# A change to a kernel

A Trainium2 kernel in raw Bass. Each change is traced through the code before it is run; then its result is given, and at the end why.

## The inputs

From the reference program:

~~~python
kernel_name = 'mk_xattn_seq_d2_seqx_r2_5af85a'
~~~

The reference program's inputs, by name, type and shape:

~~~text
x: float32 [16, 256, 512]
ctx_1024: float32 [16, 256, 512]
L0_xattn_ln1_g: float32 [512]
L0_xattn_ln1_b: float32 [512]
L0_xattn_ln2_g: float32 [512]
L0_xattn_ln2_b: float32 [512]
L0_xattn_ln3_g: float32 [512]
L0_xattn_ln3_b: float32 [512]
L0_xattn_a1_wq: float32 [512, 512]
L0_xattn_a1_wk: float32 [512, 512]
L0_xattn_a1_wv: float32 [512, 512]
L0_xattn_a1_wo: float32 [512, 512]
L0_xattn_a1_bo: float32 [512]
L0_xattn_a2_wq: float32 [512, 512]
L0_xattn_a2_wk: float32 [512, 512]
L0_xattn_a2_wv: float32 [512, 512]
L0_xattn_a2_wo: float32 [512, 512]
L0_xattn_a2_bo: float32 [512]
L0_xattn_ff_w1: float32 [512, 4096]
L0_xattn_ff_b1: float32 [4096]
L0_xattn_ff_w2: float32 [2048, 512]
L0_xattn_ff_b2: float32 [512]
L0_xattn_d_q1: float32 [1]
L0_xattn_d_k1: float32 [1]
L0_xattn_d_v1: float32 [1]
L0_xattn_d_w1: float32 [1]
L0_xattn_d_q2: float32 [1]
L0_xattn_d_k2: float32 [1]
L0_xattn_d_v2: float32 [1]
L0_xattn_d_w2: float32 [1]
L1_xattn_ln1_w: float32 [512]
L1_xattn_ln1_b: float32 [512]
L1_xattn_ln2_w: float32 [512]
L1_xattn_ln2_b: float32 [512]
L1_xattn_Wq: float32 [512, 512]
L1_xattn_bq: float32 [512]
L1_xattn_Wk: float32 [512, 512]
L1_xattn_bk: float32 [512]
L1_xattn_Wv: float32 [512, 512]
L1_xattn_bv: float32 [512]
~~~

## The kernel

This version passes the check below. Parts that the changes do not touch are left out, as marked.

~~~python
from contextlib import ExitStack
import concourse.bass as bass
from concourse import mybir
P = 128
ALU = mybir.AluOpType
ACT = mybir.ActivationFunctionType
F32 = mybir.dt.float32
BF16 = mybir.dt.bfloat16
F32R = mybir.dt.float32r
AX_X = mybir.AxisListType.X
B, TOK, D = 16, 256, 512
TT = TOK // P
KC = D // P
H0, DH0 = 16, 32
H1, DH1 = 8, 64
FF = 2048
FC = FF // P
GROUPS = H0 // 2
EPS = 1e-5
SCALE0 = DH0 ** -0.5
SCALE1 = DH1 ** -0.5
ROUND = 12582912.0
QMIN, QMAX, WMAX = -128.0, 127.0, 255.0
NAMES = ["x", "ctx_1024"] + ["L0_xattn_" + n for n in (
# ... lines 25 to 28 left out
def build(nc, t, out):
    ctx = ExitStack()
    def sb(stack, name, shape, dt=F32):
        return stack.enter_context(nc.sbuf_tensor(name, shape, dt))
    def ps(stack, name, shape, dt=F32):
        return stack.enter_context(nc.psum_tensor(name, shape, dt))
    def sem(name):
        return ctx.enter_context(nc.semaphore(name))
    with ctx:
# ... lines 38 to 40 left out
        mid = nc.dram_tensor("mid_dram", (B, P, TT, D), F32).ap()
# ... lines 42 to 71 left out
            def load(dst, src):
                sp.dma_start(dst, src).then_inc(consts_loaded, 16)
                n_consts[0] += 16
# ... lines 75 to 81 left out
        N_CONSTS = 16 * (len(cols) + 1 + 4 + 8)
        def w_view(w):
            return w.rearrange("(k p) n -> p k n", p=P)
        def ln_sems(tag):
            return {k: sem(f"{tag}_{k}") for k in ("bn_stats_done", "moments_done", "vare_done", "rstd_done",
                                                   "xhat_done")}
        def ln_stats(dve, s, src, n):
            for j in range(TT):
                nc.vector.bn_stats(bn[:, j, :], src[:, j, :]).then_inc(s["bn_stats_done"], 1)
            dve.wait_ge(s["bn_stats_done"], TT * (n + 1))
            nc.vector.memset(spacer[:], 0.0)
            for j in range(TT):
                nc.vector.bn_aggr(mv[:, j, :], bn[:, j, :]).then_inc(s["moments_done"], 1)
        def ln_rstd(pool, s, n):
            pool.wait_ge(s["moments_done"], TT * (n + 1))
            nc.gpsimd.tensor_tensor(vare[:], mv[:, :, 1], eps[:], ALU.add).then_inc(s["vare_done"], 1)
            pool.wait_ge(s["vare_done"], n + 1)
            nc.gpsimd.tensor_tensor(rstd[:], vare[:], neghalf[:], ALU.pow).then_inc(s["rstd_done"], 1)
        def ln_xhat(dve, s, src, dst, n):
            dve.wait_ge(s["rstd_done"], n + 1)
            for j in range(TT):
                nc.vector.tensor_scalar(dst[:, j, :], src[:, j, :], mv[:, j, 0:1], rstd[:, j:j + 1],
                                        ALU.subtract, ALU.mult).then_inc(s["xhat_done"], 1)
        def transpose_chunks(bank, src, j):
            for c in range(2):
                for tt in range(TT):
                    k = 2 * j + c
                    last = nc.tensor.transpose(bank[:, c * TOK + tt * P:c * TOK + (tt + 1) * P],
                                               src[:, tt, k * P:(k + 1) * P], ident[:])
            return last
        def by_channel(bank, w, xT, j):
            for c in range(2):
                m = 2 * j + c
                for k in range(KC):
                    last = nc.tensor.matmul(bank[:, c * TOK:(c + 1) * TOK], w[:, k, m * P:(m + 1) * P], xT[:, k, :],
                                            start=(k == 0), stop=(k == KC - 1))
            return last
        def by_token(bank, w, xT, j):
            for k in range(KC):
                last = nc.tensor.matmul(bank[:], xT[:, k, j * P:(j + 1) * P], w[:, k, :],
                                        start=(k == 0), stop=(k == KC - 1))
            return last
        def split_matmul(acc, lhs, rhs, start, stop):
            for i, (l, r) in enumerate(((0, 0), (0, 1), (1, 0))):
                last = nc.tensor.matmul(acc, lhs(l), rhs(r), start=(start and i == 0), stop=(stop and i == 2))
            return last
# ... lines 128 to 134 left out
        def by_token_split(bank, w, xT, j):
            for k in range(KC):
                last = split_matmul(bank[:], lambda l: xT[:, l, k, j * P:(j + 1) * P], lambda r: w[:, r, k, :],
                                    k == 0, k == KC - 1)
            return last
        def affine_act(dst, bank, j, g, b, done):
            for c in range(2):
                k = 2 * j + c
                last = nc.scalar.activation(dst[:, k, :], bank[:, c * TOK:(c + 1) * TOK], ACT.Identity,
                                            bias=b[:, k:k + 1], scale=g[:, k:k + 1])
            last.then_inc(done, 1)
        def affine_dve(dst, bank, j, g, b, done):
            for c in range(2):
                k = 2 * j + c
                last = nc.vector.tensor_scalar(dst[:, k, :], bank[:, c * TOK:(c + 1) * TOK], g[:, k:k + 1],
                                               b[:, k:k + 1], ALU.mult, ALU.add)
            last.then_inc(done, 1)
        PHASE2_FILLS = {0: [("q1", 0)], 1: [("q1", 1)], 2: [("k1", 0)], 3: [("k1", 1)], 4: [("o1", 0)],
                        5: [("o1", 1)], 6: [("v1", 0)], 7: [("ctxT", 0), ("ctxT", 1), ("v1", 1)]}
        PHASE1_FILLS = {0: [("h2T", 0), ("h2T", 1), ("k2", 0)], 1: [("q2", 0)], 2: [("q2", 1)], 3: [("k2", 1)],
                        4: [("o2", 0)], 5: [("o2", 1)], 6: [("v2", 0)], 7: [("hT", 0), ("hT", 1), ("v2", 1)]}
        def without(fills, *names):
            return {g: [f for f in fs if f[0] not in names] for g, fs in fills.items()}
        def listed(*phases):
            return [f for fills in phases for g in range(GROUPS) for f in fills.get(g, [])]
        def both(*names):
            return [(n, j) for n in names for j in range(2)]
        FIRST_FILLS = without(PHASE1_FILLS, "o2")
        ORDER = {
            "first": both("hT@0", "q1@0", "k1@0", "v1@0", "ctxT", "o1", "hT@1", "q1@1", "k1@1", "v1@1")
            + listed(FIRST_FILLS),
            "loop": listed(PHASE2_FILLS, PHASE1_FILLS),
            "peeled": listed(PHASE2_FILLS, without(PHASE1_FILLS, "hT")),
            "last": listed({4: [("o1", 0)], 5: [("o1", 1)], 7: both("ctxT")}) + both("o2")
            + listed(without(PHASE1_FILLS, "hT", "o2")) + both("o2@15"),
        }
        ROUNDS = B - 3
        def bank_of(stage, name, j):
            return 1 - j if name == "q2" else j
        def fills_of(stage, bank):
            return [f for f in ORDER[stage] if bank_of(stage, *f) == bank]
        def before(stage, b, name, j):
            bank = bank_of(stage, name, j)
            n = fills_of(stage, bank).index((name, j))
            if stage != "first":
                n += len(fills_of("first", bank))
                n += len(fills_of("loop", bank)) * (b if stage == "loop" else ROUNDS)
            if stage == "last":
                n += len(fills_of("peeled", bank))
            return n
        QUANTISED = ("q1", "k1", "v1", "q2", "k2", "v2")
        def kind_of(name):
            return name.split("@")[0]
        def quantised_before(stage, b, name, j):
            def those(s):
                return [f for f in ORDER[s] if kind_of(f[0]) in QUANTISED]
            n = those(stage).index((name, j))
            if stage != "first":
                n += len(those("first")) + len(those("loop")) * (b if stage == "loop" else ROUNDS)
            if stage == "last":
                n += len(those("peeled"))
            return n
        class Phase:
            def __init__(self, a, n, stage, b, fills, q_at, v_at, o_fill=None):
                self.a, self.n, self.stage, self.b, self.fills = a, n, stage, b, fills
                self.q_at, self.v_at, self.o_fill = q_at, v_at, o_fill
            def group(self, g):
                return GROUPS * self.n + g
            def steps(self, g):
                return self.fills.get(g, [])
        def at(stage, b, name, j):
            return (stage, b, name, j)
        def phase2(stage, b, n, fills, o_stage=None):
            if stage == "loop":
                base = 18 + 12 * b
            elif stage == "peeled":
                base = 18 + 12 * ROUNDS
            else:
                base = 18 + 12 * (ROUNDS + 1) + (6 if b == B - 1 else 0)
            return Phase(1, n, stage, b, fills, (base - 4, base - 2), base,
                         (stage, b, "o2" if isinstance(b, int) and b == B - 1 else "o1", 1))
        def phase1(stage, b, n, fills):
            base = 18 + 12 * (b if stage == "loop" else ROUNDS)
            return Phase(0, n, stage, b, fills, (base + 3, base + 4), base + 6, (stage, b, "o2", 1))
        TURNED = ("hT", "h2T", "ctxT")
        def turned_before(stage, b, name, j, kinds=TURNED):
            def those(s, fills=None):
                return [f[0] for f in (ORDER[s] if fills is None else fills)
                        if f[1] == 0 and kind_of(f[0]) in TURNED]
            n = 0
            if stage != "first":
                n += len(those("first")) + len(those("loop")) * (b if stage == "loop" else ROUNDS)
            if stage == "last":
                n += len(those("peeled"))
            here = those(stage, ORDER[stage][:ORDER[stage].index((name, j))])
            while here and kind_of(here[-1]) not in kinds:
                here.pop()
            return n + len(here)
        WEIGHTS = ("a1_wq", "a1_wk", "a1_wv", "a2_wk", "a2_wq", "a2_wv")
        W_CHUNKS = len(WEIGHTS) * KC
        STAGES = 2 * TT
        FIRST_CHUNKS = 3 * KC
        P_A = Phase(0, 0, "first", 0, {7: both("ctxT")}, (3, 4), 6)
        P_B = Phase(0, 1, "first", -1, FIRST_FILLS, (9, 10), 12, ("first", 0, "o1", 1))
        P_Y = phase2("last", B - 2, 30, {4: [("o1", 0)], 5: [("o1", 1)], 7: both("ctxT")})
        P_Z = phase2("last", B - 1, 31, {})
        def round_phases(stage, b):
            two_ = phase2(stage, b, 2 * b + 2, PHASE2_FILLS)
            fills = PHASE1_FILLS if stage == "loop" else without(PHASE1_FILLS, "hT")
            one_ = phase1(stage, b, 2 * b + 3, fills)
            if stage == "loop":
                prev = Phase(0, 2 * b + 1, "loop", b - 1, PHASE1_FILLS, None, 18 + 12 * b - 6, one_.o_fill)
            else:
                prev = phase1("loop", b - 1, 2 * b + 1, PHASE1_FILLS)
            return prev, two_, one_
        with ExitStack() as one:
            rows.update({n: sb(one, "r_" + n, [P, D]) for n in ("a1_bo", "a2_bo")})
# ... lines 252 to 259 left out
            turned = sb(one, "turned", [P, KC, TOK])
            hT = sb(one, "hT", [P, 2, KC, TOK], F32R)
            ctxT = sb(one, "ctxT", [P, 2, KC, TOK], F32R)
            oT = sb(one, "oT", [P, KC, TOK])
            qT = [sb(one, f"qT{i}", [P, KC, TOK], BF16) for i in range(2)]
# ... lines 265 to 278 left out
            S = [ps(one, f"S{i}", [P, 2, 2, TOK]) for i in range(2)]
            T = ps(one, "T", [P, 2, TT, TOK], BF16)
            O = ps(one, "O", [P, 2, TOK])
            PJ = [ps(one, f"PJ{i}", [P, 512]) for i in range(2)]
# ... lines 283 to 310 left out
            def stage_of(c):
                i = c % STAGES
                return (x1 if i < TT else x2)[:, i % TT, :]
            def act_weight_high(act, c):
                act.wait_ge(w_staged[c % STAGES], 16 * (c // STAGES + 1))
                nc.scalar.copy(w1[WEIGHTS[c // KC]][:, 0, c % KC, :], stage_of(c)).then_inc(w_high_done, 1)
            def dve_weight_low(dve, c):
                dve.wait_ge(w_high_done, c + 1)
                w = w1[WEIGHTS[c // KC]]
                nc.vector.tensor_tensor(w[:, 1, c % KC, :], stage_of(c), w[:, 0, c % KC, :],
                                        ALU.subtract).then_inc(w_low_done, 1)
            def chunks_beside(g):
                n = -(-(W_CHUNKS - FIRST_CHUNKS) // GROUPS)
                return range(FIRST_CHUNKS + n * g, min(FIRST_CHUNKS + n * (g + 1), W_CHUNKS))
            def wait_filled(eng, where):
                eng.wait_ge(pj_filled[bank_of(where[0], *where[2:])], before(*where) + 1)
            def wait_emptied(eng, where):
                eng.wait_ge(pj_emptied[bank_of(where[0], *where[2:])], before(*where) + 1)
            def ln_x1(b):
                return 2 * b + 2 if not (isinstance(b, int) and b == B - 1) else 2 * b + 1
            def ln_x(b):
                return 2 * b - 1
            def wait_weight(pe, name):
                pe.wait_ge(w_low_done, KC * (WEIGHTS.index(name) + 1))
            def pe_fill(pe, where):
# ... lines 336 to 363 left out
                else:
                    from_ctx = kind in ("k2", "v2")
                    pe.wait_ge(turned_low_done, 2 * turned_before(*where, ("ctxT",) if from_ctx else ("hT", "h2T")))
                    w = "a" + kind[1] + "_w" + kind[0]
                    if stage == "first":
# ... lines 369 to 372 left out
            def pe_scores(pe, ph, g):
                pe.wait_ge(quantised, ph.q_at[g // (GROUPS // 2)])
                if not (isinstance(ph.n, int) and ph.n == 0 and g < 2):
                    pe.wait_ge(exp_done, 4 * (ph.group(g) - 1))
# ... lines 377 to 395 left out
            def pe_pv(pe, ph, g):
# ... lines 397 to 399 left out
                if g % (GROUPS // 2) == 0 and not (isinstance(ph.n, int) and ph.n == 0 and g == 0):
                    pe.wait_ge(oT_done, 2 * ph.n + g // (GROUPS // 2))
                for i in range(2):
                    h = 2 * g + i
# ... lines 404 to 430 left out
            def pe_drain(pe, ph):
                for g in range(3):
                    if g < 2:
                        pe_transpose_probs(pe, ph, g + GROUPS - 2)
                    pe_pv(pe, ph, g + GROUPS - 3)
# ... lines 436 to 445 left out
            def parts_of(where):
                return ctxT if kind_of(where[2]) == "ctxT" else hT
# ... lines 448 to 471 left out
            def act_pT(act, ph, g):
                n = ph.group(g)
                act.wait_ge(prob_transposed, n + 1)
                if not (isinstance(n, int) and n < 2):
                    act.wait_ge(pv_done, n - 1)
                nc.scalar.copy(pT[:, g % 2], T[:]).then_inc(pT_done, 1)
            def act_oT(act, ph, half):
                act.wait_ge(pv_done, ph.group((half + 1) * GROUPS // 2))
                if half == 0 and ph.o_fill:
                    wait_filled(act, ph.o_fill)
                nc.scalar.activation(oT[:, 2 * half:2 * half + 2, :], O[:], ACT.Copy,
                                     scale=wv_scale[:, ph.a:ph.a + 1]).then_inc(oT_done, 1)
            def late(ph, prev, g):
                p, s = (ph, g - 1) if g else (prev, GROUPS - 1)
                if p is None:
                    return []
                return [at(p.stage, p.b, n, j) for n, j in p.steps(s) if kind_of(n) not in ("hT", "h2T", "ctxT")]
            def transposed(ph, g, j):
                return [at(ph.stage, ph.b, n, i) for n, i in ph.steps(g)
                        if kind_of(n) in ("hT", "h2T", "ctxT") and i == j]
            def act_phase(act, ph, prev):
                for g in range(GROUPS):
                    if ph is P_A:
                        for c in chunks_beside(g):
                            act_weight_high(act, c)
                    for where in late(ph, prev, g):
                        if kind_of(where[2]) in QUANTISED:
                            act_shift(act, where)
                    if g == 7:
# ... lines 501 to 504 left out
                        act_transposed(act, where)
                    act_exp(act, ph, g)
                    if g >= 2:
                        act_pT(act, ph, g - 2)
                    elif prev:
                        act_pT(act, prev, g + GROUPS - 2)
            def act_drain(act, ph):
                for where in late(None, ph, 0):
                    act_shift(act, where)
                for g in range(2):
                    act_pT(act, ph, g + GROUPS - 2)
                act_oT(act, ph, 1)
            def dve_quantise(dve, where):
                stage, b, name, j = where
                n = quantised_before(*where)
                bank = bank_of(stage, name, j)
                wait_emptied(dve, where)
                nc.vector.tensor_scalar(shifted[:, bank, :], shifted[:, bank, :], ROUND + QMAX, ROUND + QMIN,
                                        ALU.min, ALU.max).then_inc(clipped, 1)
                dst = DEST[kind_of(name)]
                dst = dst[:, j, :] if name[0] == "v" else dst[:, 2 * j:2 * j + 2, :].rearrange("p c n -> p (c n)")
                dve.wait_ge(clipped, n + 1)
                nc.vector.tensor_scalar(dst, shifted[:, bank, :], ROUND, None, ALU.subtract).then_inc(quantised, 1)
            def dve_transposed(dve, where):
                stage, b, name, j = where
                n = turned_before(stage, b, name, 0)
                wait_filled(dve, where)
                if kind_of(name) == "ctxT":
                    nc.vector.tensor_copy(turned[:, 2:4, :], PJ[1][:].rearrange("p (c n) -> p c n", c=2)).then_inc(
                        pj_emptied[1], 1)
                else:
                    i = "2" if kind_of(name) == "h2T" else "1"
                    affine_dve(turned, PJ[1], 1, cols[f"ln{i}_g"], cols[f"ln{i}_b"], pj_emptied[1])
                wait_emptied(dve, where)
                parts = parts_of(where)
                nc.vector.tensor_copy(parts[:, 0, 2:4, :], turned[:, 2:4, :]).then_inc(turned_high_done, 1)
                dve.wait_ge(turned_high_done, 2 * (n + 1))
                nc.vector.tensor_tensor(parts[:, 1, 2:4, :], turned[:, 2:4, :], parts[:, 0, 2:4, :],
                                        ALU.subtract).then_inc(turned_low_done, 1)
            def dve_max(dve, ph, g):
                dve.wait_ge(scores_done, ph.group(g) + 1)
                nc.vector.tensor_reduce(negmax[:, g % 2, :], S[g % 2][:].rearrange("p i q n -> p (i q) n"), AX_X,
                                        ALU.max, negate=True).then_inc(max_done, 1)
            def dve_probs(dve, ph, g):
                n = ph.group(g)
                s = g % 2
                dve.wait_ge(dsum_done, n + 1)
                nc.vector.reciprocal(rsum[:, s, :], dsum[:, s, :]).then_inc(rsum_done, 1)
                dve.wait_ge(rsum_done, n + 1)
                for i in range(4):
                    nc.vector.tensor_scalar(e[:, s, i, :], e[:, s, i, :], rsum[:, s, i:i + 1], WMAX, ALU.mult,
                                            ALU.min).then_inc(prob_scaled, 1)
                dve.wait_ge(prob_scaled, 4 * (n + 1))
                if not (isinstance(n, int) and n < 2):
                    dve.wait_ge(prob_transposed, n - 1)
                nc.vector.tensor_scalar(pq[:, s], e[:, s], ROUND, ROUND, ALU.add,
                                        ALU.subtract).then_inc(prob_quantised, 1)
            def dve_residual(dve, where):
                stage, b, name, j = where
                seq = {"first": 0, "last": B - 1 if name in ("o1", "o2@15") else B - 2}.get(
                    stage, b + 1 if name == "o1" else b)
                wait_filled(dve, where)
                if name == "o1":
                    if j == 0:
                        dve.wait_ge(x_bo_done, seq + 1)
                        if stage != "first":
                            dve.wait_ge(x1_bo_done, seq)
                    src, dst = x_bo, x1
                else:
                    if j == 0:
                        dve.wait_ge(x1_bo_done, seq + 1)
                    src, dst = x2, x2
                nc.vector.tensor_tensor(dst[:, j, :], PJ[j][:], src[:, j, :], ALU.add).then_inc(pj_emptied[j], 1)
            def dve_ln_x1(dve, stage, b, m):
                for j in range(TT):
                    wait_emptied(dve, (stage, b, "o1", j))
                ln_stats(dve, ln, x1, m)
            def dve_phase(dve, ph, prev, nxt):
                for g in range(GROUPS):
                    if ph is P_A:
                        for c in chunks_beside(g):
                            dve_weight_low(dve, c)
                    if g + 1 < GROUPS:
                        dve_max(dve, ph, g + 1)
                    elif nxt:
                        dve_max(dve, nxt, 0)
                    for where in transposed(ph, g, 1):
                        dve_transposed(dve, where)
                    if g:
                        dve_probs(dve, ph, g - 1)
                    elif prev:
                        dve_probs(dve, prev, GROUPS - 1)
                    for where in late(ph, prev, g):
                        (dve_quantise if kind_of(where[2]) in QUANTISED else dve_residual)(dve, where)
                    if ("o1", 1) in ph.steps(5):
                        if g == 6:
                            dve_ln_x1(dve, ph.stage, ph.b, ln_x1(ph.b + 1))
                        if g == 7:
                            ln_xhat(dve, ln, x1, xhat, ln_x1(ph.b + 1))
                    if ("hT", 1) in ph.steps(7):
                        if g == 3:
                            dve.wait_ge(x_loaded, 16 * (ph.b + 4))
                            ln_stats(dve, ln, x_in, ln_x(ph.b + 3))
                        if g == 5:
                            ln_xhat(dve, ln, x_in, xhat, ln_x(ph.b + 3))
            def dve_drain(dve, ph):
                dve_probs(dve, ph, GROUPS - 1)
                for where in late(None, ph, 0):
                    dve_quantise(dve, where)
            def pool_bias(pool, ph, g):
                pool.wait_ge(max_done, ph.group(g) + 1)
                nc.gpsimd.tensor_tensor(bias[:, g % 2, :], negmax[:, g % 2, :], qk_scale4[:, ph.a, :],
                                        ALU.mult).then_inc(bias_done, 1)
            def pool_dsum(pool, ph, g):
                pool.wait_ge(exp_done, 4 * (ph.group(g) + 1))
                nc.gpsimd.tensor_tensor(dsum[:, g % 2, :], sums[:, g % 2, :], delta_w4[:, ph.a, :],
                                        ALU.mult).then_inc(dsum_done, 1)
            def pool_x_bo(pool, b):
                pool.wait_ge(x_loaded, 16 * (b + 1))
                for j in range(TT):
                    ins = nc.gpsimd.tensor_tensor(x_bo[:, j, :], x_in[:, j, :], rows["a1_bo"][:], ALU.add)
                ins.then_inc(x_bo_done, 1)
            def pool_x1_bo(pool, b):
                pool.wait_ge(x2_stored, 16 * b + 1)
                for j in range(TT):
                    ins = nc.gpsimd.tensor_tensor(x2[:, j, :], x1[:, j, :], rows["a2_bo"][:], ALU.add)
                ins.then_inc(x1_bo_done, 1)
            def pool_turned_low(pool, where):
                n = turned_before(*where)
                pool.wait_ge(turned_high_done, 2 * (n + 1))
                parts = parts_of(where)
                nc.gpsimd.tensor_tensor(parts[:, 1, 0:2, :], turned[:, 0:2, :], parts[:, 0, 0:2, :],
                                        ALU.subtract).then_inc(turned_low_done, 1)
            def pool_phase(pool, ph, nxt):
                for g in range(GROUPS):
                    if g + 1 < GROUPS:
                        pool_bias(pool, ph, g + 1)
                    elif nxt:
                        pool_bias(pool, nxt, 0)
                    for where in transposed(ph, g, 0):
                        pool_turned_low(pool, where)
                    if ph.a == 1 and g == 2 and ("o1", 1) in ph.steps(5):
                        pool_x1_bo(pool, ph.b)
                    pool_dsum(pool, ph, g)
                    if g == 6 and ("o1", 1) in ph.steps(5):
                        ln_rstd(pool, ln, ln_x1(ph.b + 1))
                        if ph.stage != "last":
                            for j in range(TT):
                                wait_emptied(pool, (ph.stage, ph.b, "o1", j))
                            pool_x_bo(pool, ph.b + 2)
                    if g == 3 and ("hT", 1) in ph.steps(7):
                        ln_rstd(pool, ln, ln_x(ph.b + 3))
            DELTA = {"q1": 0, "k1": 1, "v1": 2, "q2": 4, "k2": 5, "v2": 6}
            DEST = {"q1": qT[0], "k1": kT[0], "v1": vQ[0], "q2": qT[1], "k2": kT[1], "v2": vQ[1]}
            HEAVY0 = [("first", 0, n, j) for n in ("q1@0", "k1@0", "v1@0") for j in range(2)]
            HEAVY1 = [("first", 0, n, j) for n in ("q1@1", "k1@1", "v1@1") for j in range(2)]
            TAIL = [("last", B - 2, n, j) for g in range(GROUPS)
                    for n, j in without(PHASE1_FILLS, "hT", "o2").get(g, [])]
            with nc.Block() as block:
                @block.sync
                def _(sp):
                    sp.dma_start(x_in[:], x_v[0]).then_inc(x_loaded, 16)
                    load_consts(sp)
# ... lines 668 to 679 left out
                    sp.dma_start(x_in[:], x_v[1]).then_inc(x_loaded, 16)
                    wait_filled(sp, ("first", 0, "ctxT", 1))
                    sp.dma_start(ctx_in[:], ctx_v[1]).then_inc(ctx_loaded, 16)
                    sp.wait_ge(ln["xhat_done"], 2 * TT)
                    sp.wait_ge(x_bo_done, 2)
                    sp.dma_start(x_in[:], x_v[2]).then_inc(x_loaded, 16)
                    def store(stage, b, name="o2"):
                        for j in range(TT):
                            wait_emptied(sp, (stage, b, name, j))
                        sp.dma_start(mid[B - 1 if name == "o2@15" else b], x2[:]).then_inc(x2_stored, 16)
                    with sp.Fori(0, ROUNDS) as b:
                        sp.wait_ge(x_bo_done, b + 3)
                        sp.dma_start(x_in[:], x_v[b + 3]).then_inc(x_loaded, 16)
                        wait_filled(sp, ("loop", b, "ctxT", 1))
                        sp.dma_start(ctx_in[:], ctx_v[b + 2]).then_inc(ctx_loaded, 16)
                        store("loop", b)
                    wait_filled(sp, ("peeled", ROUNDS, "ctxT", 1))
                    sp.dma_start(ctx_in[:], ctx_v[B - 1]).then_inc(ctx_loaded, 16)
                    store("peeled", ROUNDS)
# ... lines 699 to 702 left out
                def _(pool):
# ... lines 704 to 719 left out
                    for j in range(TT):
                        wait_emptied(pool, ("first", 0, "o1", j))
                    pool_x_bo(pool, 1)
                    pool_turned_low(pool, ("first", 0, "hT@1", 0))
# ... lines 724 to 839 left out
                def _(pe):
# ... lines 841 to 857 left out
                    pe.wait_ge(wo_loaded[1], 16)
                    with pe.Fori(0, ROUNDS) as b:
                        prev, two_, one_ = round_phases("loop", b)
                        pe_phase(pe, two_, prev, one_)
                        pe_phase(pe, one_, two_, phase2("loop", b + 1, 2 * b + 4, {}))
                    prev, two_, one_ = round_phases("peeled", ROUNDS)
                    pe_phase(pe, two_, prev, one_)
                    pe_phase(pe, one_, two_, P_Y)
                    pe_phase(pe, P_Y, one_, None)
                    pe_drain(pe, P_Y)
                    for j in range(2):
                        pe_fill(pe, ("last", B - 2, "o2", j))
                    for where in TAIL:
                        pe_fill(pe, where)
                    pe_scores(pe, P_Z, 0)
                    pe_phase(pe, P_Z, None, None)
                    pe_drain(pe, P_Z)
                    for j in range(2):
                        pe_fill(pe, ("last", B - 2, "o2@15", j))
        HC = FC // 2
        with ExitStack() as both_halves:
            w2 = {n: sb(both_halves, "w_" + n, [P, KC, D]) for n in ("Wq", "Wk", "Wv")}
            part = nc.dram_tensor("part_dram", (B, P, TT, D), F32).ap()
            late_w_loaded = sem("late_w_loaded")
            for half in range(2):
              attends = half == 1
              tag = "AB"[half]
              with ExitStack() as two:
                up = sb(two, "up" + tag, [P, HC, 2, KC, 2, P], F32R)
                down = sb(two, "down" + tag, [P, HC, 2, D], F32R)
                stage = sb(two, "stage" + tag, [P, 3, 1024])
                stage_up = stage[:, 0:2, :].rearrange("p s (g k n) -> p s g k n", g=2, k=KC)
                stage_down = stage[:, 2, :].rearrange("p (s d) -> p s d", s=2)
                e4 = stage[:, 0, :].rearrange("p (s t n) -> p s t n", s=2, t=TT)
                p4T = stage[:, 1, :].rearrange("p (s t n) -> p s t n", s=2, t=TT)
                res = stage[:, 2, :].rearrange("p (t d) -> p t d", t=TT)
                y_in = sb(two, "y_in" + tag, [P, TT, D])
                base = sb(two, "base" + tag, [P, TT, D])
                x3 = sb(two, "x3" + tag, [P, TT, D])
                xhatB = sb(two, "xhatB" + tag, [P, TT, D])
                h3T = sb(two, "h3T" + tag, [P, KC, TOK])
                h3_parts = sb(two, "h3_parts" + tag, [P, 2, KC, TOK], F32R)
                gate = sb(two, "gate" + tag, [P, 2, TOK])
                mid_act = sb(two, "mid_act" + tag, [P, 2, TOK])
                mid_parts = sb(two, "mid_parts" + tag, [P, 2, 2, TOK], F32R)
                if attends:
                    kv_in = sb(two, "kv_in", [P, TT, D])
                    x3_bv = sb(two, "x3_bv", [P, TT, D])
                    xhatA = sb(two, "xhatA", [P, TT, D])
                    cT = sb(two, "cT", [P, KC, TOK])
                    h4T = sb(two, "h4T", [P, KC, TOK])
                    q4T = sb(two, "q4T", [P, KC, TOK])
                    k4T = sb(two, "k4T", [P, KC, TOK])
                    v4 = sb(two, "v4", [P, TT, D])
                    negmax4 = sb(two, "negmax4", [P, 2, TT])
                    sums4 = sb(two, "sums4", [P, TT, H1])
                    rsum4 = sb(two, "rsum4", [P, TT, H1])
                AG = [ps(two, f"AG{i}{tag}", [P, 512]) for i in range(2)]
                Y = [ps(two, f"Y{i}{tag}", [P, 512]) for i in range(2)]
                XT = [ps(two, f"XT{i}{tag}", [P, 512]) for i in range(2)]
# ... lines 918 to 951 left out
                STATS_AT, TURN_AT = (4, None) if attends else (3, 6)
                BASE_UNIT = 16 if attends else 1
                FILLS = (0, 1, 2, 3) + (("k", "v", "q") if attends else ())
                def fill2(b, name):
                    return len(FILLS) * b + FILLS.index(name)
                LNS = ("cT", "h3T'", "h4T") if attends else ("h3T'",)
                def ln_no(b, name, last=False):
                    if name == "h3T":
                        return 0
                    return 1 + len(LNS) * b + LNS.index(name) - (1 if last and name == "h4T" else 0)
                def pe_turn(pe, b, name, j, last=False):
                    n = ln_no(b, name, last)
                    pe.wait_ge(xt_emptied[j], n)
                    pe.wait_ge(ln4["xhat_done"], TT * (n + 1))
                    transpose_chunks(XT[j], xhatB if name in ("h3T", "h3T'") else xhatA, j).then_inc(xt_filled[j], 1)
                def pe_project(pe, b, name, j, last=False):
                    pe.wait_ge(ag_emptied[j], fill2(b, name))
                    for i in range(2):
                        pe.wait_ge(xt_emptied[i], ln_no(b, "h4T" if name == "q" else "cT", last) + 1)
                    if name == "v":
                        ins = by_token(AG[j], w2["Wv"], cT, j)
                    else:
                        ins = by_channel(AG[j], w2["W" + name], h4T if name == "q" else cT, j)
                    ins.then_inc(ag_filled[j], 1)
# ... lines 976 to 985 left out
                def pe_down(pe, b, f):
                    pe.wait_ge(mid_low_done, HC * b + f + 1)
                    if f == 0:
                        pe.wait_ge(x3_done, TT * b)
                    for tt in range(TT):
                        ins = split_matmul(Y[tt][:], lambda l: mid_parts[:, f % 2, l, tt * P:(tt + 1) * P],
                                           lambda r: down[:, f, r, :], f == 0, f == HC - 1)
                    ins.then_inc(down_done, 1)
                def pe_scores4(pe, b, h):
# ... lines 995 to 1004 left out
                    ins.then_inc(scores4_done, 1)
                def pe_transpose4(pe, b, h):
                    n = H1 * b + h
                    pe.wait_ge(exp4_done, TT * (n + 1))
                    if h >= 1:
                        pe.wait_ge(p4T_done, n)
                    for qt in range(TT):
                        for kc in range(TT):
                            ins = nc.tensor.transpose(T4[:, kc, qt * P:(qt + 1) * P],
                                                      e4[:, h % 2, qt, kc * P:(kc + 1) * P], ident[:])
                    ins.then_inc(probs4_transposed, 1)
                def pe_pv4(pe, b, h):
                    n = H1 * b + h
                    pe.wait_ge(p4T_done, n + 1)
                    for qt in range(TT):
                        for kc in range(TT):
                            ins = nc.tensor.matmul(O4[qt][:, h * DH1:(h + 1) * DH1],
                                                   p4T[:, h % 2, kc, qt * P:(qt + 1) * P],
                                                   v4[:, kc, h * DH1:(h + 1) * DH1], start=(kc == 0),
                                                   stop=(kc == TT - 1))
                    ins.then_inc(pv4_done, 1)
                def q_ready(b):
                    return fill2(b, "q") + 1
                def pe_sequence2(pe, b, attend=attends, last=False):
                    pe.wait_ge(h3_low_done, 2 * (b + 1))
                    for f in range(HC):
                        if f == TURN_AT and not attends and not last:
                            for j in range(2):
                                pe_turn(pe, b, "h3T'", j)
                        pe_up(pe, b, f)
                        if attend:
                            pe_scores4(pe, b - 1, f)
                            if f >= 1:
                                pe_transpose4(pe, b - 1, f - 1)
                        if f >= 1:
                            pe_down(pe, b, f - 1)
                        if attend and f >= 2:
                            pe_pv4(pe, b - 1, f - 2)
                    if attend:
                        pe_transpose4(pe, b - 1, H1 - 1)
                        pe_pv4(pe, b - 1, H1 - 2)
                    pe_down(pe, b, HC - 1)
                    if attend:
                        pe_pv4(pe, b - 1, H1 - 1)
                    if attends:
                        for j in range(2):
                            pe_turn(pe, b, "cT", j)
                        for j in range(2):
                            pe_project(pe, b, "k", j, last)
                        if not last:
                            for j in range(2):
                                pe_turn(pe, b, "h3T'", j)
                        pe_project(pe, b, "v", 0, last)
                        for j in range(2):
                            pe_turn(pe, b, "h4T", j, last)
                        pe_project(pe, b, "v", 1, last)
                        for j in range(2):
                            pe_project(pe, b, "q", j, last)
                def affine_of(name):
                    base_name, dst = {"c": ("p_ln2", lambda: cT), "h3": ("ln3", lambda: h3T),
                                      "h4": ("p_ln1", lambda: h4T)}[name.split("T")[0]]
                    g = cols[base_name + ("_w" if base_name[0] == "p" else "_g")]
                    return dst(), g, cols[base_name + "_b"]
                def act_weights_high(act, f):
                    act.wait_ge(up_staged[f % 2], 32 * (f // 2 + 1))
                    nc.scalar.copy(up[:, f, 0].rearrange("p k g n -> p g k n"), stage_up[:, f % 2]).then_inc(
                        w_high_done, 1)
                    act.wait_ge(down_staged[f % 2], 16 * (f // 2 + 1))
                    nc.scalar.copy(down[:, f, 0, :], stage_down[:, f % 2, :]).then_inc(w_high_done, 1)
                def act_post(act, b, name, last=False):
                    if name in ("h3T", "cT", "h3T'", "h4T"):
                        act.wait_ge(xt_filled[0], ln_no(b, name, last) + 1)
                        if name == "h3T'":
# ... lines 1078 to 1107 left out
                def act_exp4(act, b, h):
                    act.wait_ge(max4_done, H1 * b + h + 1)
                    for qt in range(TT):
                        nc.scalar.activation(e4[:, h % 2, qt, :], S4[:, qt, :], ACT.Exp,
                                             bias=negmax4[:, h % 2, qt:qt + 1],
                                             accum_out=sums4[:, qt, h:h + 1]).then_inc(exp4_done, 1)
                def act_p4T(act, b, h):
                    act.wait_ge(probs4_transposed, H1 * b + h + 1)
                    if h >= 2:
                        act.wait_ge(pv4_done, H1 * b + h - 1)
                    nc.scalar.copy(p4T[:, h % 2], T4).then_inc(p4T_done, 1)
                def act_sequence2(act, b, attend=attends, last=False):
                    for f in range(HC):
                        if isinstance(b, int) and b == 0 and f + 1 < HC:
# ... lines 1122 to 1192 left out
                def dve_max4(dve, b, h):
                    dve.wait_ge(scores4_done, H1 * b + h + 1)
                    nc.vector.tensor_reduce(negmax4[:, h % 2, :], S4, AX_X, ALU.max, negate=True).then_inc(
                        max4_done, 1)
                def dve_result(dve, b):
                    dve.wait_ge(exp4_done, TT * H1 * (b + 1))
                    nc.vector.reciprocal(rsum4[:], sums4[:]).then_inc(rsum4_done, 1)
                    dve.wait_ge(rsum4_done, b + 1)
                    dve.wait_ge(pv4_done, H1 * (b + 1))
                    dve.wait_ge(stored, 16 * b + 1)
                    dve.wait_ge(x3_bv_done, b + 1)
# ... lines 1204 to 1212 left out
                def dve_x3(dve, b):
# ... lines 1214 to 1219 left out
                    for j in range(TT):
                        nc.vector.tensor_tensor(x3[:, j, :], Y[j][:], base[:, j, :], ALU.add).then_inc(x3_done, 1)
                def dve_sequence2(dve, b, attend=attends, last=False):
                    for f in range(HC):
                        if isinstance(b, int) and b == 0 and f + 1 < HC:
# ... lines 1225 to 1260 left out
                def pool_base(pool, b):
                    pool.wait_ge(y_loaded, 16 * (b + 1))
                    pool.wait_ge(x3_done, TT * b)
                    for j in range(TT):
                        ins = nc.gpsimd.tensor_tensor(base[:, j, :], y_in[:, j, :], rows["ff_b2"][:], ALU.add)
                    ins.then_inc(base_ready, 1)
                def pool_h3_low(pool, b):
                    pool.wait_ge(h3_high_done, 2 * (b + 1))
                    nc.gpsimd.tensor_tensor(h3_parts[:, 1, 0:2, :], h3T[:, 0:2, :], h3_parts[:, 0, 0:2, :],
                                            ALU.subtract).then_inc(h3_low_done, 1)
                def pool_mid_low(pool, b, f):
                    pool.wait_ge(mid_high_done, HC * b + f + 1)
                    nc.gpsimd.tensor_tensor(mid_parts[:, f % 2, 1, :], mid_act[:, f % 2, :],
                                            mid_parts[:, f % 2, 0, :], ALU.subtract).then_inc(mid_low_done, 1)
# ... lines 1275 to 1294 left out
                with nc.Block() as block:
                    @block.sync
                    def _(sp):
                        def load_y(b):
                            sp.dma_start(y_in[:], mid[b]).then_inc(y_loaded, 16)
                        def load_base(b):
                            sp.dma_start(base[:], part[b]).then_inc(base_ready, 16)
                        def load_kv(b):
                            sp.dma_start(kv_in[:], ctx_v[b]).then_inc(kv_loaded, 16)
                        def h3_normed(b):
                            return TT * (ln_no(b, "h3T'") + 1)
                        def loads(b, b1, b2, normed):
# ... lines 1307 to 1311 left out
                            if attends:
                                sp.wait_ge(ln4["xhat_done"], TT * (ln_no(b, "cT") + 1))
                                load_kv(b1)
                                sp.wait_ge(x3_done, TT * (b + 1))
# ... lines 1316 to 1384 left out
                    def _(act):
                        act_weights_high(act, 0)
                        act_post(act, 0, "h3T")
                        act_h3_high(act, 0)
                        act_sequence2(act, 0, attend=False)
                        with act.Fori(1, B - 1) as b:
                            act_sequence2(act, b)
                        act_sequence2(act, B - 1, last=True)
                        if attends:
                            for h in range(H1 + 1):
                                if h < H1:
                                    act_exp4(act, B - 1, h)
                                if h:
                                    act_p4T(act, B - 1, h - 1)
                    @block.tensor
                    def _(pe):
                        for j in range(2):
                            pe_turn(pe, 0, "h3T", j)
                        if attends:
                            pe.wait_ge(late_w_loaded, 16 * 3)
                        pe_sequence2(pe, 0, attend=False)
                        with pe.Fori(1, B - 1) as b:
                            pe_sequence2(pe, b)
                        pe_sequence2(pe, B - 1, last=True)
                        if attends:
                            for h in range(H1 + 2):
                                if h < H1:
                                    pe_scores4(pe, B - 1, h)
                                if 1 <= h <= H1:
                                    pe_transpose4(pe, B - 1, h - 1)
                                if h >= 2:
                                    pe_pv4(pe, B - 1, h - 2)
def layout(inputs):
    import numpy as np
    a = {}
    for n, v in inputs.items():
        v = np.asarray(v)
        n = n.replace("L0_xattn_", "").replace("L1_xattn_", "p_")
        n = {"ctx_1024": "ctx", "p_Wq": "Wq", "p_Wk": "Wk", "p_Wv": "Wv", "p_bq": "bq", "p_bk": "bk",
             "p_bv": "bv"}.get(n, n)
        if n in ("Wq", "Wk", "Wv"):
            v = v.T
        if v.ndim == 1 and n not in ("a1_bo", "a2_bo", "ff_b2", "bv") and v.shape[0] > 1:
            v = v.reshape(-1, 128).T
        a[n] = np.ascontiguousarray(v)
    return a
def kernel(**inputs):
    import numpy as _np
    import concourse.bacc as _bacc
    from concourse import mybir as _mybir
    from concourse.bass_utils import run_bass_kernel_spmd as _run
    nc = _bacc.Bacc("TRN2", target_bir_lowering=False, num_devices=1)
    arrays, t = {}, {}
    for name, a in layout(inputs).items():
        arrays[f"in_{name}_dram"] = a
        t[name] = nc.dram_tensor(f"in_{name}_dram", a.shape, _mybir.dt.from_np(a.dtype), kind="ExternalInput").ap()
    out = nc.dram_tensor("out_dram", (B, TOK, D), F32, kind="ExternalOutput").ap()
# ... lines 1442 to 1445 left out
~~~

## The check

Each version is built for the chip and then run in the instruction-level simulator with its race detector on. The run must end, and the outputs must be finite and agree with the reference within bounds. A version can fail by a data race, a semaphore race, a deadlock, NaN or inf, wrong values, a read of memory that it has not written, or a refusal by the build. The simulator fills memory that was never written with NaN and refuses most reads of bytes that still belong to an earlier tile.

## Change 1, to the kernel above

~~~diff
--- before.py
+++ after.py
@@ -149,10 +149,12 @@
                 last = nc.vector.tensor_scalar(dst[:, k, :], bank[:, c * TOK:(c + 1) * TOK], g[:, k:k + 1],
                                                b[:, k:k + 1], ALU.mult, ALU.add)
             last.then_inc(done, 1)
-        PHASE2_FILLS = {0: [("q1", 0)], 1: [("q1", 1)], 2: [("k1", 0)], 3: [("k1", 1)], 4: [("o1", 0)],
-                        5: [("o1", 1)], 6: [("v1", 0)], 7: [("ctxT", 0), ("ctxT", 1), ("v1", 1)]}
+        PHASE2_FILLS = {0: [("q1", 0)], 1: [("q1", 1)], 2: [("k1", 0)], 3: [("k1", 1)],
+                         4: [("ctxT", 0), ("ctxT", 1), ("o1", 0)], 5: [("o1", 1)], 6: [("v1", 0)], 7: [("v1", 1)]}
         PHASE1_FILLS = {0: [("h2T", 0), ("h2T", 1), ("k2", 0)], 1: [("q2", 0)], 2: [("q2", 1)], 3: [("k2", 1)],
-                        4: [("o2", 0)], 5: [("o2", 1)], 6: [("v2", 0)], 7: [("hT", 0), ("hT", 1), ("v2", 1)]}
+                         4: [("o2", 0)], 5: [("o2", 1)], 6: [("hT", 0), ("hT", 1), ("v2", 0)], 7: [("v2", 1)]}
+        CTX_AT, HT_AT = 4, 6
+        STATS_X_AT, XHAT_X_AT = 3, 5
         def without(fills, *names):
             return {g: [f for f in fs if f[0] not in names] for g, fs in fills.items()}
         def listed(*phases):
@@ -165,7 +167,7 @@
             + listed(FIRST_FILLS),
             "loop": listed(PHASE2_FILLS, PHASE1_FILLS),
             "peeled": listed(PHASE2_FILLS, without(PHASE1_FILLS, "hT")),
-            "last": listed({4: [("o1", 0)], 5: [("o1", 1)], 7: both("ctxT")}) + both("o2")
+            "last": listed(without(PHASE2_FILLS, "q1", "k1", "v1")) + both("o2")
             + listed(without(PHASE1_FILLS, "hT", "o2")) + both("o2@15"),
         }
         ROUNDS = B - 3
@@ -234,9 +236,9 @@
         W_CHUNKS = len(WEIGHTS) * KC
         STAGES = 2 * TT
         FIRST_CHUNKS = 3 * KC
-        P_A = Phase(0, 0, "first", 0, {7: both("ctxT")}, (3, 4), 6)
+        P_A = Phase(0, 0, "first", 0, {CTX_AT: both("ctxT")}, (3, 4), 6)
         P_B = Phase(0, 1, "first", -1, FIRST_FILLS, (9, 10), 12, ("first", 0, "o1", 1))
-        P_Y = phase2("last", B - 2, 30, {4: [("o1", 0)], 5: [("o1", 1)], 7: both("ctxT")})
+        P_Y = phase2("last", B - 2, 30, without(PHASE2_FILLS, "q1", "k1", "v1"))
         P_Z = phase2("last", B - 1, 31, {})
         def round_phases(stage, b):
             two_ = phase2(stage, b, 2 * b + 2, PHASE2_FILLS)
@@ -601,11 +603,11 @@
                             dve_ln_x1(dve, ph.stage, ph.b, ln_x1(ph.b + 1))
                         if g == 7:
                             ln_xhat(dve, ln, x1, xhat, ln_x1(ph.b + 1))
-                    if ("hT", 1) in ph.steps(7):
-                        if g == 3:
+                    if ("hT", 1) in ph.steps(HT_AT):
+                        if g == STATS_X_AT:
                             dve.wait_ge(x_loaded, 16 * (ph.b + 4))
                             ln_stats(dve, ln, x_in, ln_x(ph.b + 3))
-                        if g == 5:
+                        if g == XHAT_X_AT:
                             ln_xhat(dve, ln, x_in, xhat, ln_x(ph.b + 3))
             def dve_drain(dve, ph):
                 dve_probs(dve, ph, GROUPS - 1)
@@ -652,7 +654,7 @@
                             for j in range(TT):
                                 wait_emptied(pool, (ph.stage, ph.b, "o1", j))
                             pool_x_bo(pool, ph.b + 2)
-                    if g == 3 and ("hT", 1) in ph.steps(7):
+                    if g == STATS_X_AT and ("hT", 1) in ph.steps(HT_AT):
                         ln_rstd(pool, ln, ln_x(ph.b + 3))
             DELTA = {"q1": 0, "k1": 1, "v1": 2, "q2": 4, "k2": 5, "v2": 6}
             DEST = {"q1": qT[0], "k1": kT[0], "v1": vQ[0], "q2": qT[1], "k2": kT[1], "v2": vQ[1]}
~~~

### Trace

1. Hunks in order.
 - Fill tables: ctxT moves from phase-2 group 7 to group 4, ahead of ("o1", 0). hT moves from phase-1 group 7 to group 6, ahead of ("v2", 0). Touched: order on PJ[0], PJ[1], pj_filled, pj_emptied, turned, hT and ctxT parts. Four constants are added: 4, 6, 3, 5.
 - ORDER["last"]: now listed from PHASE2_FILLS without q1, k1, v1.
 - P_A: its ctxT pair moves to group 4. P_Y: the same filtered table.
 - dve_phase: the hT test looks at group 6; stats stay at 3, xhat at 5.
 - pool_phase: the same for ln_rstd at 3.
 No shape, buffer or new operand appears, so space is unchanged.

2. Counts on the banks. `bank_of` gives j, except 1 - j for q2. Bank 1 in "first": hT@0, q1@0, k1@0, v1@0, ctxT, o1, hT@1, q1@1, k1@1, v1@1 make 10; FIRST_FILLS adds h2T, q2 (j=0), k2, hT, v2, making 15. Bank 1 in "loop" is now q1, k1, ctxT, o1, v1, h2T, q2(0), k2, o2, hT, v2: 11 entries, indices 0 to 10. The total is the same as before, so `before` stays consistent between iterations. In "last" the list begins ctxT0, ctxT1, o10, o11, which is what P_Y issues. ORDER matches the issue order there.

3. Does `turned_before` still name the right parts? For ("loop", b, "v2", 0), `here` is [ctxT, h2T, hT]; with kinds ("ctxT",) it pops to [ctxT], the one needed. For v1, `here` is [ctxT] and pops to empty, so n covers everything through the previous hT. For k2, [ctxT, h2T] pops to [ctxT]. In "first", v2 pops back to the second entry, ctxT. The count holds in each case.

4. Are parts overwritten while still needed? hT parts hold h2T until q2 at groups 1 and 2; the new hT fill is at 6, later on PE. The Trainium skill states that matmuls start and complete in program order, so a filled hT bank implies that q2 has finished reading. ctxT parts are read by k2 and v2, the last at phase-1 group 7; the next ctxT fill is at phase-2 group 4, later on PE. `parts_of` writers come after that fill. This closes.

5. Is xhat ready for hT at group 6? DVE runs `ln_xhat(dve, ln, x_in, ...)` at g == 5 of the phase, and ln_rstd is issued on Pool at g == 3 after the stats. h2T was filled from xhat at group 0. The data is there before group 6. For ctxT, sync loads ctx_v[1] after `wait_filled(sp, ("first", 0, "ctxT", 1))`, then ctx_v[b + 2] after each loop ctxT; an earlier ctxT makes that wait easier, and nothing before it in sync's loop depends on a later ctxT (`x_bo_done` b + 3 is met by preceding Pool work: 3 needs phase 2's group 6, after ctxT).

6. Consumer order at group 4 of phase 2. DVE issues in group g: dve_max, then `for where in transposed(ph, g, 1)`, then dve_probs, then `late(ph, prev, g)`, which is the fills of group g - 1. At g = 4 that is dve_transposed(ctxT,1) followed by late ("k1", 1), both bank 1. Can ctxT,1 be filled while DVE waits for it? Bank 1 must first be freed of k1,1. That entry is quantised, and in dve_quantise `wait_emptied(dve, where)` precedes the clip, with no pj_emptied increment there; ACT frees it by act_shift in its own late loop, which stands before act_transposed. act_shift's lines are left out; its plausible needs are the fill and the earlier q1,1 quantise, which DVE did at g = 2. No cycle shows. The phase-1 group-0 case, v1,1 then h2T,1, has the same shape.

7. Bank 0 at group 4: k1,0 (group 2) is shifted at late g = 3; then ctxT,0, freed by ACT's act_transposed (body left out); then o1,0, freed by DVE at late g = 5. Bank 1's o1,1 comes after ctxT,1, freed within dve_transposed. `dve_ln_x1` at g = 6 waits for both o1 entries, the second emptied at late g = 6. Late runs before that in the same g, so it closes.

8. Consumer order at group 6 of phase 1. The late list there is steps(5) = ("o2", 1). o2 is not quantised, so it goes to dve_residual, whose `nc.vector.tensor_tensor(dst[:, j, :], PJ[j][:], ...).then_inc(pj_emptied[j], 1)` is what frees bank 1. But dve_transposed(hT,1) now stands before it in group 6, beginning with `wait_filled(dve, where)`.

9. First place this could bite: P_B has FIRST_FILLS, without o2. At its g = 6 there is no late item; bank 1's previous user is k2,1, shifted by ACT at g = 4. P_B passes this point.

10. Loop, b = 0, phase one_. before("loop", 0, "o2", 1) = 15 + 8 = 23, and hT,1 = 15 + 9 = 24.
 - DVE at g = 6: dve_max for g = 7, then `wait_filled` for hT,1: pj_filled[1] >= 25.
 - PE at the fill of hT,1 must have pj_emptied[1] >= 24, meaning that o2,1 has been read out.
 - The 24th increment is the residual of o2,1, which DVE issues only after dve_transposed and dve_probs of g = 6.
 Is o2,1's release perhaps elsewhere? dve_residual is the only printed code for a non-quantised late fill, and at g = 5 late gives only o2,0. So DVE waits for PE and PE waits for DVE.

11. PE's emptied wait is in the left-out lines of pe_fill. Its need is visible: bank 1 holds the o2,1 product that DVE has not read, and pj_emptied is the sole release recorded for bank reuse. Before the change, hT,1 was filled at g = 7 while o2,1 was read at late g = 6, and group 7's late entry was v2,0, on bank 0 and freed by ACT; that is why the old placement had no cycle.

12. Later trips: the same cycle would stand at every loop b (b = 5: 78 entries before o2,1, 79 before hT,1). Peeled omits hT and has none. P_Y has ctxT at 4 with no late k1, and o1 after it; no cycle there.

13. Weighing. The turned counts, parts reuse, xhat timing and ctxT placement close. The hT move puts a DVE wait for PJ[1] ahead of DVE's own release of PJ[1], on every schedule, first at loop b = 0, phase 1, group 6. DVE's queue is strict FIFO by the Trainium skill (VectorE page and PSUM page alike), so no later residual can pass the wait. PE stalls, the other engines follow, and the forecast is a deadlock. The one reservation is PE's unseen wait; without it the fault would be an overwrite of o2,1.

Verdict before the run: it deadlocks (chance of passing: 3 in 100).

### Result

The version deadlocked.

~~~text
DeadlockException: Deadlock detected!
simulate(): machine quiescent with 9 timeline(s) still parked — deadlock:
  Core 0: ACT waits for PE, PE waits for ACT.
  The program has branches, so an instruction said to be still to come may never run.
  Core 0: ACT is stuck at I-2671 (EventSemaphore, just before kernel.py:479): prob_transposed (Sem141) is 28 and must be >= 29. PE I-3933 (Matmult, kernel.py:395) adds 1 on each pass of its loop, and PE is stuck in that loop at I-4648; 49 more instructions would add to it.
  Core 0: PE is stuck at I-4648 (EventSemaphore, just before kernel.py:109): pj_emptied1 (Sem130) is 23 and must be >= 24. ACT I-2371 (Activation, kernel.py:446) adds 1 on each pass of its loop, and ACT is stuck in that loop at I-2671; 29 more instructions would add to it.
  Core 0: PL is stuck at I-486 (TensorTensor, kernel.py:638): turned_high_done (Sem118) is 15 and must be >= 16. ACT I-2478 (TensorCopy, kernel.py:463) adds 1 on each pass of its loop, and ACT is stuck in that loop at I-2671; 13 more instructions would add to it.
  Core 0: SP is stuck at I-10176 (FusedRegOps, just before kernel.py:691): pj_emptied1 (Sem130) is 23 and must be >= 24. ACT I-2371 (Activation, kernel.py:446) adds 1 on each pass of its loop, and ACT is stuck in that loo
~~~

## Trying a fix

Step 10 found it: PE's pj_emptied1 at 23, needing 24, is its wait for ("o2", 1), set off by moving hT to group 6. DVE is absent from the cut message. Releasing the residual before dve_transposed suffices and keeps the new table.

~~~diff
--- before.py
+++ after.py
@@ -591,4 +591,7 @@
                     elif nxt:
                         dve_max(dve, nxt, 0)
+                    for where in late(ph, prev, g):
+                        if kind_of(where[2]) not in QUANTISED:
+                            dve_residual(dve, where)
                     for where in transposed(ph, g, 1):
                         dve_transposed(dve, where)
@@ -598,5 +601,6 @@
                         dve_probs(dve, prev, GROUPS - 1)
                     for where in late(ph, prev, g):
-                        (dve_quantise if kind_of(where[2]) in QUANTISED else dve_residual)(dve, where)
+                        if kind_of(where[2]) in QUANTISED:
+                            dve_quantise(dve, where)
                     if ("o1", 1) in ph.steps(5):
                         if g == 6:
~~~

The residual needs only the group 5 fill, so its release lets PE fill hT,1. Pool stands in pool_turned_low, past pool_bias for group 7, so the scores that dve_max needs precede the blocked fill. Residuals of o1 and o2,0 also move ahead of dve_probs; they need no probabilities of that group. Counts and space stay the same. Left-out waits and the later, untested phases remain the risk, a modest one. Chance of passing: 87 in 100.

The patched version passed the check.

The pass confirms that the early release lets the loop finish with `hT` still in group 6; it was not run on a chip. The patch cures the fault and gives up no part of the change. It goes wider than needed: o1 and o2,0 residuals also move ahead of `dve_probs`, and no run tested that alone.

## Why change 1 failed

The rule is from the code: a DVE pass must issue its release of a bank before its wait for that bank's next fill, because nothing passes in DVE's queue, strict FIFO by the Trainium skill. Before the change the two stood a group apart, with o2,1 read at g = 6 and hT,1 awaited at g = 7. By those waits a chip would hang too (not run).

The trace in hindsight. Step 10 decided it, with steps 8 and 11; those hold.

Step 11 rested on the left-out emptied wait in `pe_fill`; the message settles it. Its headline pairs PE with ACT because ACT also adds to `pj_emptied1`, but the 24th increment is DVE's residual of o2,1. Steps 6 and 7 leaned on the left-out bodies of `act_shift` and `act_transposed`. The patched version keeps `ctxT` in group 4 and passes, so that doubt closes for the simulator. The cut message does not show DVE's wait on hT,1, but Pool's place past `pool_bias` for group 7 shows that `dve_max` had been done. In DVE's order that wait comes next.

Step 13 is right about the strict FIFO but names one page wrongly: the PSUM page and the TensorE page state it.

To carry over. When a fill is moved between groups that share a PSUM bank, check for each consuming engine that its release of the bank's previous fill is issued before its wait for the moved fill, especially where releases run one group late.
